# A change to a kernel

A Trainium2 kernel in raw Bass. Each change is traced through the code before it is run; then its result is given, and at the end why.

## The inputs

The reference program's inputs, by name, type and shape:

~~~text
L0_attn_x: float32 [16, 256, 128]
L0_attn_x_r: float32 [1, 1, 128]
L0_attn_x_w: float32 [1, 1, 128]
L0_attn_x_k: float32 [1, 1, 128]
L0_attn_x_v: float32 [1, 1, 128]
L0_attn_x_a: float32 [1, 1, 128]
L0_attn_x_g: float32 [1, 1, 128]
L0_attn_W_r: float32 [128, 128]
L0_attn_W_w: float32 [128, 128]
L0_attn_W_k: float32 [128, 128]
L0_attn_W_v: float32 [128, 128]
L0_attn_W_a: float32 [128, 128]
L0_attn_W_g: float32 [128, 128]
L0_attn_W_out: float32 [128, 128]
L0_attn_b_out: float32 [128]
L0_attn_gn_w: float32 [128]
L0_attn_gn_b: float32 [128]
L0_ffn_Wg: float32 [4, 128, 4]
L0_ffn_bg: float32 [4, 4]
L0_ffn_W1: float32 [4, 128, 512]
L0_ffn_b1: float32 [4, 512]
L0_ffn_W2: float32 [4, 512, 128]
L0_ffn_b2: float32 [4, 128]
~~~

## The kernel

This version passes the check below. Parts that the changes do not touch are left out, as marked.

~~~python
import numpy as np
import concourse.bass as bass
from concourse import mybir
from contextlib import ExitStack
D = 128
SEQS, LEN = 16, 256
TOK = SEQS * LEN
E, F, R = 4, 512, 4
FT = F // D
BLK = 512
NB = TOK // BLK
TPB = BLK // D
RP = 32
RT = BLK // RP
TURNS = R * NB
STEPS = TURNS * E
PASSES = TURNS // 2
GRP, GW = 16, 8
LN_EPS = 1e-5
GN_EPS = 0.00064
RSQRT_SEED = float(0x5F3759DF)
WARM_UP = 40
SPLIT_PASSES = 3
TAIL_PASS = PASSES - 3
DMA = 16
SPLITS = 5
QUADS = 4
def batch_of(k):
    return k if k < NB else NB + (k - NB) // QUADS
WG_AT = (QUADS - 1) * RP
P_R, P_W, P_K, P_V, P_A, P_G = range(6)
assert PASSES == SEQS and BLK == 2 * LEN
def mixer_gated_experts(nc, x, proj_t, mixes, wout_t, chan_vecs, wg, bg, w1, b1, w2, b2, cw_scratch, out):
    f32 = mybir.dt.float32
    f32r = mybir.dt.float32r
    i32 = mybir.dt.int32
    ALU = mybir.AluOpType
    ACT = mybir.ActivationFunctionType
    AX = mybir.AxisListType
    with ExitStack() as ctx:
        def sb(name, shape, dt=f32):
            return ctx.enter_context(nc.sbuf_tensor(name, shape, dt))
        def bank(name):
            return ctx.enter_context(nc.psum_tensor(name, [128, 512], f32))
        def sem(name):
            return ctx.enter_context(nc.semaphore(name))
        xn_t = sb("xn_t", [128, SEQS, LEN + 1])
        cur = sb("cur", [128, TOK])
# ... lines 49 to 61 left out
        ident = sb("ident", [128, 128])
# ... lines 63 to 65 left out
        tmp = sb("tmp", [128, 2, BLK])
# ... lines 67 to 94 left out
        th, o, xr = (sb(n, [128, 2, BLK]) for n in ("th", "o", "xr"))
# ... lines 96 to 103 left out
        rb = bank("r_bank")
        pb = bank("p_bank")
# ... lines 106 to 115 left out
        edge_zeroed, summed = sem("edge_zeroed"), sem("summed")
        cur_split = sem("cur_split")
        up_done = sem("up_done")
        gelu_done = sem("gelu_done")
        g_hi_done = sem("g_hi_done")
        g_lo_done = sem("g_lo_done")
        down_done = sem("down_done")
        combined = sem("combined")
        r_full, r_empty = sem("r_full"), sem("r_empty")
        p_full, p_empty = sem("p_full"), sem("p_empty")
        lgd_ready, lgth_ready = sem("lgd_ready"), sem("lgth_ready")
        cw_ready, cw_saved = sem("cw_ready"), sem("cw_saved")
        cwb_ready = [sem(f"cwb_ready{q}") for q in range(2)]
        xm_ready = sem("xm_ready")
        m_ready, mn_ready, go_ready = sem("m_ready"), sem("mn_ready"), sem("go_ready")
        dve_step = sem("dve_step")
        th_ready, z_ready = sem("th_ready"), sem("z_ready")
        x_again = [sem(f"x_again{q}") for q in range(2)]
        stored = [sem(f"stored{q}") for q in range(2)]
        def as_f32(ap):
            return ap.bitcast(f32)
        def norm_scale(engine, off, tiles):
            for c in tiles:
                h, t = c // TPB, c % TPB
                ins = engine.tensor_scalar(xn_st[:, h, t * D:(t + 1) * D], cur[:, off + c * D:off + (c + 1) * D],
                                           mean[:, c:c + 1], rstd[:, c:c + 1], ALU.subtract, ALU.mult)
                if t == TPB - 1:
                    ins.then_inc(xn_ready, 1)
        GATEW, SMALL, MIXW = 2, 4, 2
        J_RW, J_AG, J_KV, J_MIXED, J_MN, J_S = range(6)
        JOBS = 6
        def norming(i):
            return i < SPLIT_PASSES
        def ending(i):
            return i >= TAIL_PASS
        def routed(i):
            return SPLIT_PASSES <= i <= TAIL_PASS and i % 2 == 1
# ... lines 153 to 167 left out
        R_BEFORE = 3
# ... lines 169 to 172 left out
        r_jobs[PASSES - 1, "end_7"] = R_BEFORE + len(r_jobs)
        def end_job(b):
            i = TAIL_PASS + b // 2
            if i < PASSES:
                return r_jobs[i, "end_odd" if b % 2 else "end_even"]
            return r_jobs[PASSES - 1, f"end_{b}"]
        def splits_at(i, t):
            if norming(i):
                return {3: (2 * i + 2,), 7: (2 * i + 3,)}.get(t, ())
            if i == SPLIT_PASSES:
                return {1: (2 * i + 2, 2 * i + 3), 3: (2 * i + 4, 2 * i + 5)}.get(t, ())
            if i <= TAIL_PASS:
                return {1: (2 * i + 4,), 3: (2 * i + 5,)}.get(t, ())
            return ()
        block = ctx.enter_context(nc.Block())
        @block.sync
        def _(sp):
            def load_x(c):
                sp.dma_start(cur[:, c * BLK:(c + 1) * BLK].rearrange("p (t d) -> p t d", t=TPB),
                             x[c * BLK:(c + 1) * BLK, :].rearrange("(t p) d -> p t d", p=128)).then_inc(x_loaded[c], DMA)
            load_x(0)
            load_x(1)
            for e in range(E):
                sp.dma_start(w1_raw[:, e, :], w1[e]).then_inc(w1_loaded[e], DMA)
            sp.dma_start(w2_raw, w2.rearrange("e (t p) h -> p (e t) h", p=128)).then_inc(w2_loaded, DMA)
            sp.dma_start(b1_c[:, :], b1).then_inc(small_loaded, DMA)
            sp.dma_start(vec[:, :], chan_vecs).then_inc(small_loaded, DMA)
            sp.dma_start(mix[:, :], mixes).then_inc(small_loaded, DMA)
            sp.dma_start(b2_c[:, :], b2).then_inc(small_loaded, DMA)
            sp.dma_start(wo_raw, wout_t).then_inc(mixw_loaded, DMA)
            sp.dma_start(proj_raw, proj_t.rearrange("d (k j) -> d k j", k=6)).then_inc(mixw_loaded, DMA)
            for c in range(2, NB):
                load_x(c)
            def spread_gates(k):
                q, n = k % 2, batch_of(k)
                row = RP * (k % QUADS if k >= NB else 0)
                sp.wait_ge(cw_ready, n + 1)
                if k >= 2:
                    sp.wait_ge(combined, 2 + E * (k - 1))
                sp.dma_start(cw_scratch[q].rearrange("p c -> (p c)").rearrange("(e t c) -> t e c", e=E, t=RT),
                             cw[row:row + RT, n % 2, :].rearrange("t (e c) -> t e c", e=E)).then_inc(cw_saved, DMA)
                sp.wait_ge(cw_saved, DMA * (k + 1))
                sp.dma_start(cw_b[:, q, :],
                             cw_scratch[q].rearrange("p c -> (p c)").partition_broadcast(128)).then_inc(cwb_ready[q], DMA)
            def load_x_again(b):
                if b >= 2:
                    sp.wait_ge(r_empty, end_job(b - 2) + 1)
                sp.dma_start(xr[:, b % 2, :].rearrange("p (t d) -> p t d", t=TPB),
                             x[b * BLK:(b + 1) * BLK, :].rearrange("(t p) d -> p t d", p=128)).then_inc(x_again[b % 2], DMA)
            def store(b):
                sp.wait_ge(r_empty, end_job(b) + 1)
                sp.dma_start(out[b * BLK:(b + 1) * BLK, :].rearrange("(t p) d -> p t d", p=128),
                             o[:, b % 2, :].rearrange("p (t d) -> p t d", t=TPB)).then_inc(stored[b % 2], DMA)
            spread_gates(0)
            for i in range(TAIL_PASS):
                spread_gates(2 * i + 1)
                spread_gates(2 * i + 2)
            for i in range(TAIL_PASS, PASSES):
                b = 2 * (i - TAIL_PASS)
                load_x_again(b)
                load_x_again(b + 1)
                spread_gates(2 * i + 1)
                store(b)
                if i < PASSES - 1:
                    spread_gates(2 * i + 2)
                else:
                    load_x_again(NB - 2)
                store(b + 1)
            load_x_again(NB - 1)
            store(NB - 2)
            store(NB - 1)
            for q in range(2):
                sp.wait_ge(stored[q], DMA * (NB // 2))
        @block.gpsimd
        def _(pool):
            pool.memset(ident[:, :], 0.0).then_inc(made, 1)
            pool.memset(ahead[:, :, :, :], 0.0).then_inc(made, 1)
            pool.wait_ge(made, 2)
            pool.affine_select(out=ident[:, :], in_=ident[:, :], compare_op=ALU.not_equal, fill=1.0,
                               base=0, pattern=[[-1, 128]], channel_multiplier=1).then_inc(made, 1)
            pool.memset(cw_e[:, :, :], 0.0).then_inc(gates_padded, 1)
            pool.memset(xn_t[:, :, 0:1], 0.0).then_inc(edge_zeroed, 1)
            for e in range(E):
                pool.wait_ge(hi_split, e + 1)
                nc.gpsimd.tensor_tensor(w1_lo[:, e, :], w1_raw[:, e, :], as_f32(w1_hi[:, e, :]),
                                        ALU.subtract).then_inc(lo_split, 1)
            for e in range(E):
                h = slice(e * FT, (e + 1) * FT)
                pool.wait_ge(hi_split, E + e + 1)
                nc.gpsimd.tensor_tensor(w2_lo[:, h, :], w2_raw[:, h, :], as_f32(w2_hi[:, h, :]),
                                        ALU.subtract).then_inc(lo_split, 1)
            pool.wait_ge(hi_split, 2 * E + 2)
            nc.gpsimd.tensor_tensor(wo_lo[:, :], wo_raw, as_f32(wo_hi[:, :]), ALU.subtract).then_inc(lo_split, 1)
            nc.gpsimd.tensor_tensor(pj_lo[:, :, :], proj_raw, as_f32(pj_hi[:, :, :]), ALU.subtract).then_inc(lo_split, 1)
            for i in range(PASSES):
                for t in range(8):
                    s = 8 * i + t
                    if norming(i) and (1 if i > 0 else 3) <= t <= 4:
                        pool.wait_ge(rstd_ready, i + 2)
                        if t >= 3:
                            pool.wait_ge(xn_ready, 2 * i + 3)
                        norm_scale(nc.gpsimd, (i + 1) * (2 * BLK), (2 * t - 2, 2 * t - 1))
                    pool.wait_ge(combined, s + 3)
                    if s > 0:
                        pool.wait_ge(summed, DMA * s)
                    pool.dma_start(cur[:, s // E % NB * BLK:(s // E % NB + 1) * BLK], tmp[:, t % 2, :],
                                   accum_op=ALU.add).then_inc(summed, DMA)
        @block.scalar
        def _(act):
            act.dma_start(wg_c[:, :, :], wg.rearrange("d (r e) -> d r e", r=R)).then_inc(gate_loaded, DMA)
            act.dma_start(bg_b[:, :], bg.partition_broadcast(128)).then_inc(gate_loaded, DMA)
            act.wait_ge(made, 3)
            nc.scalar.activation(th[:, 0, 0:1], ident[:, 0:1], ACT.Gelu_apprx_tanh)
            for e in range(E):
                act.wait_ge(w1_loaded[e], DMA)
                nc.scalar.activation(w1_hi[:, e, :], w1_raw[:, e, :], ACT.Copy).then_inc(hi_split, 1)
            def router_tanh(k):
                n, p = batch_of(k), slice(0, RP if k < NB else QUADS * RP)
                act.wait_ge(lgd_ready, n + 1)
                nc.scalar.activation(lg_th[p, :], lg_d[p, :], ACT.Tanh).then_inc(lgth_ready, 1)
            def hidden(s1, e, gb, first=None, between=None):
                if first is not None:
                    first()
                if s1 == 0:
                    act.wait_ge(lo_split, E)
                else:
                    act.wait_ge(down_done, s1)
                for half in range(2):
                    for ft in (2 * half, 2 * half + 1):
                        act.wait_ge(up_done, 4 * s1 + ft + 1)
                        nc.scalar.activation(g[:, gb, ft * BLK:(ft + 1) * BLK], hb[ft][:, :], ACT.Gelu_apprx_tanh,
                                             bias=b1_c[:, e * FT + ft:e * FT + ft + 1]).then_inc(gelu_done, 1)
                    act.wait_ge(gelu_done, 4 * s1 + 2 * half + 2)
                    h = slice(half * FT * BLK // 2, (half + 1) * FT * BLK // 2)
                    nc.scalar.activation(g_hi[:, gb, h], g[:, gb, h], ACT.Copy).then_inc(g_hi_done, 1)
                    if half == 0 and between is not None:
                        between()
            def one_pass(i):
                def take_rw():
                    act.wait_ge(p_full, JOBS * i + J_RW + 1)
                    nc.scalar.activation(rw[:, :, :], pb[:, :].rearrange("p (a t) -> p a t", a=2), ACT.Tanh,
                                         scale=0.5).then_inc(p_empty, 1)
                def take_ag():
                    act.wait_ge(p_full, JOBS * i + J_AG + 1)
                    nc.scalar.activation(ag[:, :, :], pb[:, :].rearrange("p (a t) -> p a t", a=2), ACT.Tanh,
                                         scale=0.5).then_inc(p_empty, 1)
                def take_kv():
                    act.wait_ge(p_full, JOBS * i + J_KV + 1)
                    nc.scalar.activation(kv[:, 0, :], pb[:, 0:LEN], ACT.Tanh)
                    nc.scalar.activation(kv[:, 1, :], pb[:, LEN:2 * LEN], ACT.Copy).then_inc(p_empty, 1)
                def take_s():
                    act.wait_ge(p_full, JOBS * i + J_S + 1)
                    nc.scalar.activation(xn_t[:, i, 1:LEN + 1], pb[:, 0:LEN],
                                         ACT.Identity, bias=vec[:, 2:3]).then_inc(p_empty, 1)
                first = {1: take_rw, 2: take_ag, 3: take_kv, 7: take_s}
                between = {}
                if i <= SPLIT_PASSES:
                    between[2] = lambda: router_tanh(2 * i + 1)
                if norming(i) or routed(i):
                    between[6] = lambda: router_tanh(2 * i + 2)
                if ending(i):
                    b = 2 * (i - TAIL_PASS)
                    between[0] = lambda: end_tanh(b)
                    between[4] = lambda: end_tanh(b + 1)
                if i == PASSES - 1:
                    between[6] = lambda: end_tanh(NB - 2)
                for t in range(8):
                    if i == PASSES - 1 and t == 7:
                        take_s()
                    else:
                        hidden(8 * i + t + 1, (t + 1) % 4, (t + 1) % 2, first.get(t), between.get(t))
            def end_tanh(b):
                act.wait_ge(summed, DMA * (STEPS - E * (NB - b - 1)))
                if b >= 2:
                    act.wait_ge(r_full, end_job(b - 2) + 1)
                nc.scalar.activation(th[:, b % 2, :], cur[:, b * BLK:(b + 1) * BLK], ACT.Tanh,
                                     scale=0.5).then_inc(th_ready, 1)
            act.wait_ge(w2_loaded, DMA)
            for e in range(E):
                h = slice(e * FT, (e + 1) * FT)
                nc.scalar.activation(w2_hi[:, h, :], w2_raw[:, h, :], ACT.Copy).then_inc(hi_split, 1)
            act.wait_ge(mixw_loaded, DMA * MIXW)
            nc.scalar.activation(wo_hi[:, :], wo_raw, ACT.Copy).then_inc(hi_split, 1)
            nc.scalar.activation(pj_hi[:, :, :], proj_raw, ACT.Copy).then_inc(hi_split, 1)
            router_tanh(0)
            act.wait_ge(small_loaded, DMA * SMALL)
            hidden(0, 0, 0)
            act.wait_ge(lo_split, 2 * E)
            for i in range(PASSES):
                one_pass(i)
            end_tanh(NB - 1)
        @block.vector
        def _(dve):
            class Own:
                n = 0
            def link(ins):
                Own.n += 1
                ins.then_inc(dve_step, 1)
                dve.wait_ge(dve_step, Own.n)
            def inverse_root(v, n, out):
                a, b, t = y0[:, 0:n], y1[:, 0:n], yt[:, 0:n]
                link(nc.vector.tensor_scalar(a.bitcast(i32), v.bitcast(i32), -0.5, RSQRT_SEED, ALU.mult, ALU.add))
                for target in (b, a, out):
                    link(nc.vector.tensor_tensor(t, a, a, ALU.mult))
                    link(nc.vector.scalar_tensor_tensor(out=t, in0=t, scalar=-0.5, in1=v, op0=ALU.mult, op1=ALU.mult))
                    last = nc.vector.scalar_tensor_tensor(out=target, in0=t, scalar=1.5, in1=a, op0=ALU.add, op1=ALU.mult)
                    if target is not out:
                        link(last)
                    a = target
                return last
            def norm_stats(off, loaded=None):
                for t in range(2 * TPB):
                    if loaded is not None and t % TPB == 0:
                        dve.wait_ge(loaded[t // TPB], DMA)
                    last = nc.vector.bn_stats(stats[:, t, :], cur[:, off + t * D:off + (t + 1) * D])
                link(last)
                mean_a, sq_a, mean_b, sq_b = (stats[:, :, n] for n in (1, 2, 4, 5))
                nc.vector.tensor_tensor(mean[:, :], mean_a, mean_b, ALU.add)
                link(nc.vector.tensor_tensor(mdif[:, :], mean_a, mean_b, ALU.subtract))
                nc.vector.tensor_scalar(mean[:, :], mean[:, :], 0.5, None, ALU.mult)
                nc.vector.tensor_tensor(veps[:, :], sq_a, sq_b, ALU.add)
                link(nc.vector.tensor_tensor(mdif[:, :], mdif[:, :], mdif[:, :], ALU.mult))
                link(nc.vector.tensor_scalar(veps[:, :], veps[:, :], 1.0 / D, LN_EPS, ALU.mult, ALU.add))
                link(nc.vector.scalar_tensor_tensor(out=veps[:, :], in0=mdif[:, :], scalar=0.25, in1=veps[:, :],
                                                    op0=ALU.mult, op1=ALU.add))
            def norm_root():
                inverse_root(veps[:, :], 2 * TPB, rstd[:, :]).then_inc(rstd_ready, 1)
            def store_block(seq, off, job):
                dve.wait_ge(r_full, job + 1)
                dve.wait_ge(edge_zeroed, 1)
                xb = xn_t[:, seq:seq + 2, 1:LEN + 1]
                nc.vector.tensor_scalar(xb, rb[:, :].rearrange("p (b t) -> p b t", b=2), 1.0, None,
                                        ALU.mult).then_inc(r_empty, 1)
                dve.wait_ge(r_empty, job + 1)
                link(nc.vector.tensor_scalar(cur[:, off:off + BLK].rearrange("p (b t) -> p b t", b=2), xb, 1.0, None,
                                             ALU.mult))
            def split_cur(k):
                off, q = k % NB * BLK, k % SPLITS
                if k >= NB:
                    dve.wait_ge(summed, DMA * E * (k - NB + 1))
                if k >= SPLITS:
                    dve.wait_ge(up_done, E * FT * (k - SPLITS + 1))
                if k == 0 or k % NB == QUADS - 1 and k > NB:
                    nc.vector.tensor_scalar(wg_pad[:, WG_AT:WG_AT + 2 * E], as_f32(wg_hl[:, k // NB, :]), 1.0, None,
                                            ALU.mult)
                nc.vector.tensor_scalar(cur_hi[:, q, :], cur[:, off:off + BLK], 1.0, None, ALU.mult).then_inc(cur_split, 1)
                dve.wait_ge(cur_split, 2 * k + 1)
                nc.vector.tensor_tensor(cur_lo[:, q, :], cur[:, off:off + BLK], as_f32(cur_hi[:, q, :]),
                                        ALU.subtract).then_inc(cur_split, 1)
            def router_scores(k, job):
# ... lines 423 to 426 left out
                dve.wait_ge(r_full, job + 1)
                nc.vector.transpose(lgt[p, :, :].rearrange("p t c -> p (t c)"), rb[p, :]).then_inc(r_empty, 1)
                dve.wait_ge(r_empty, job + 1)
                link(nc.vector.tensor_tensor(l3, lgt[p, :, 0:E], lgt[p, :, E:2 * E], ALU.add))
                link(nc.vector.tensor_tensor(l3, l3, bg3, ALU.add))
# ... lines 432 to 444 left out
                nc.vector.scalar_tensor_tensor(out=lg_d[p, :].rearrange("p (t e) -> p t e", e=E),
                                               in0=sel_sum[p, :].unsqueeze(2).to_broadcast([rows, RT, E]), scalar=-0.5,
                                               in1=l3, op0=ALU.mult, op1=ALU.add).then_inc(lgd_ready, 1)
            def router_gates(k):
                n, p = batch_of(k), slice(0, RP if k < NB else QUADS * RP)
                dve.wait_ge(lgth_ready, n + 1)
                link(nc.vector.scalar_tensor_tensor(out=cw_e[p, :, 0:RT].rearrange("p e t -> p t e"),
                                                    in0=lg_th[p, :].rearrange("p (t e) -> p t e", e=E), scalar=1.0,
                                                    in1=half_sel[p, :].rearrange("p (t e) -> p t e", e=E),
                                                    op0=ALU.add, op1=ALU.mult))
                if n >= 2:
                    dve.wait_ge(cw_saved, DMA * (n - 1 if n < NB + 2 else NB + QUADS * (n - 1 - NB)))
                nc.vector.transpose(cw[p, n % 2, :], cw_e[p, :, :].rearrange("p e t -> p (e t)")).then_inc(cw_ready, 1)
            def g_low_part(s1, gb):
                for half in range(2):
                    dve.wait_ge(g_hi_done, 2 * s1 + half + 1)
                    h = slice(half * FT * BLK // 2, (half + 1) * FT * BLK // 2)
                    nc.vector.tensor_tensor(g_lo[:, gb, h], g[:, gb, h], as_f32(g_hi[:, gb, h]),
                                            ALU.subtract).then_inc(g_lo_done, 1)
            def combine(i, t):
                s, q, e = 8 * i + t, t // 4, t % 4
                dve.wait_ge(down_done, s + 2)
                if e == 0:
                    dve.wait_ge(cwb_ready[q], DMA * (i + 1))
                if s >= 2:
                    dve.wait_ge(summed, DMA * (s - 1))
                nc.vector.scalar_tensor_tensor(out=tmp[:, t % 2, :], in0=yb[t % 2][:, :], scalar=b2_c[:, e:e + 1],
                                               in1=cw_b[:, q, e * BLK:(e + 1) * BLK],
                                               op0=ALU.add, op1=ALU.mult).then_inc(combined, 1)
            norm_stats(0, x_loaded)
            norm_root()
            dve.wait_ge(rstd_ready, 1)
            norm_scale(nc.vector, 0, range(2 * TPB))
            dve.wait_ge(gate_loaded, DMA * GATEW)
            nc.vector.tensor_scalar(wg_hl[:, :, 0:E], wg_c[:, :, :], 1.0, None, ALU.mult).then_inc(wg_split, 1)
            dve.wait_ge(wg_split, 1)
            nc.vector.tensor_tensor(wg_hl[:, :, E:2 * E], wg_c[:, :, :], as_f32(wg_hl[:, :, 0:E]),
                                    ALU.subtract).then_inc(wg_split, 1)
            dve.wait_ge(wg_split, 2)
            dve.wait_ge(r_full, 1)
            nc.vector.tensor_scalar(cur[:, 0:BLK], rb[:, :], 1.0, None, ALU.mult).then_inc(r_empty, 1)
            dve.wait_ge(r_empty, 1)
            split_cur(0)
            dve.wait_ge(edge_zeroed, 1)
            nc.vector.tensor_scalar(xn_t[:, 0:2, 1:LEN + 1], cur[:, 0:BLK].rearrange("p (b t) -> p b t", b=2), 1.0,
# ... lines 490 to 495 left out
            nc.vector.tensor_scalar(gnw4[:, :], vec[:, 0:1], 0.25, None, ALU.mult)
            nc.vector.tensor_scalar(gnb2[:, :], vec[:, 1:2], 0.5, None, ALU.mult).then_inc(combined, 2)
            g_low_part(0, 0)
            store_block(2, BLK, 2)
# ... lines 500 to 504 left out
            def mixer_input(i, job, kinds):
                xs = xn_t[:, i, :]
                if job == 0:
                    link(nc.vector.tensor_tensor(xx[:, :], xs[:, 0:LEN], xs[:, 1:LEN + 1], ALU.subtract))
                else:
                    dve.wait_ge(xm_ready, 6 * i + 2 * job)
                for n, k in enumerate(kinds):
                    last = nc.vector.scalar_tensor_tensor(out=xm[:, n, :], in0=xx[:, :], scalar=mix[:, k:k + 1],
                                                          in1=xs[:, 1:LEN + 1], op0=ALU.mult, op1=ALU.add)
                link(last)
                b = job % 2
                if job == 2:
                    dve.wait_ge(p_full, JOBS * i + J_RW + 1)
                nc.vector.tensor_scalar(xm_hi[:, b, :, :], xm[:, :, :], 1.0, None, ALU.mult).then_inc(xm_ready, 1)
                dve.wait_ge(xm_ready, 6 * i + 2 * job + 1)
                nc.vector.tensor_tensor(xm_lo[:, b, :, :], xm[:, :, :], as_f32(xm_hi[:, b, :, :]),
                                        ALU.subtract).then_inc(xm_ready, 1)
            def mixer_scan(i):
                dve.wait_ge(p_empty, JOBS * i + J_KV + 1)
                nc.vector.tensor_scalar(dec[:, :], rw[:, 1, :], -0.5, 0.5, ALU.mult, ALU.add)
                link(nc.vector.scalar_tensor_tensor(out=uk[:, :], in0=ag[:, 0, :], scalar=1.0, in1=kv[:, 0, :],
                                                    op0=ALU.add, op1=ALU.mult))
                link(nc.vector.scalar_tensor_tensor(out=u[:, :], in0=uk[:, :], scalar=0.5, in1=kv[:, 1, :],
                                                    op0=ALU.mult, op1=ALU.mult))
                link(nc.vector.tensor_tensor_scan(st[:, :], dec[:, :], u[:, :], 0.0, ALU.mult, ALU.add))
                nc.vector.scalar_tensor_tensor(out=mixed[:, :], in0=rw[:, 0, :], scalar=1.0, in1=st[:, :],
                                               op0=ALU.add, op1=ALU.mult).then_inc(m_ready, 1)
            def mixer_norm(i):
                dve.wait_ge(p_full, JOBS * i + J_MIXED + 1)
                m3 = pb[:, 0:2 * D].rearrange("p (g c) -> p g c", c=GW)
                link(nc.vector.tensor_reduce(gsum[:, :], m3, AX.X, ALU.add))
                nc.vector.scalar_tensor_tensor(out=cen[:, :].rearrange("p (g c) -> p g c", c=GW),
                                               in0=gsum[:, :].unsqueeze(2).to_broadcast([128, 2 * GRP, GW]),
                                               scalar=-1.0 / GW, in1=m3, op0=ALU.mult, op1=ALU.add).then_inc(p_empty, 1)
                dve.wait_ge(p_empty, JOBS * i + J_MIXED + 1)
                link(nc.vector.tensor_tensor(sq[:, :], cen[:, :], cen[:, :], ALU.mult))
                link(nc.vector.tensor_reduce(gvar[:, :], sq[:, :].rearrange("p (g c) -> p g c", c=GW), AX.X, ALU.add))
                link(nc.vector.tensor_scalar(gvar[:, :], gvar[:, :], 1.0 / (4 * GW), GN_EPS, ALU.mult, ALU.add))
                link(inverse_root(gvar[:, :], 2 * GRP, rt[:, :]))
                nc.vector.tensor_tensor(mn[:, :].rearrange("p (g c) -> p g c", c=GW),
                                        cen[:, :].rearrange("p (g c) -> p g c", c=GW),
                                        rt[:, :].unsqueeze(2).to_broadcast([128, 2 * GRP, GW]),
                                        ALU.mult).then_inc(mn_ready, 1)
            def mixer_gate(i):
                dve.wait_ge(p_full, JOBS * i + J_MN + 1)
                nc.vector.tensor_scalar(gn[:, :], pb[:, 0:LEN], gnw4[:, :], gnb2[:, :], ALU.mult,
                                        ALU.add).then_inc(p_empty, 1)
                dve.wait_ge(p_empty, JOBS * i + J_MN + 1)
                link(nc.vector.scalar_tensor_tensor(out=gated[:, :], in0=ag[:, 1, :], scalar=1.0, in1=gn[:, :],
                                                    op0=ALU.add, op1=ALU.mult))
                nc.vector.tensor_scalar(go_hi[:, :], gated[:, :], 1.0, None, ALU.mult).then_inc(go_ready, 1)
                dve.wait_ge(go_ready, 2 * i + 1)
                nc.vector.tensor_tensor(go_lo[:, :], gated[:, :], as_f32(go_hi[:, :]), ALU.subtract).then_inc(go_ready, 1)
            def end_product(b):
                q = b % 2
                dve.wait_ge(th_ready, b + 1)
                link(nc.vector.scalar_tensor_tensor(out=th[:, q, :], in0=th[:, q, :], scalar=1.0,
                                                    in1=cur[:, b * BLK:(b + 1) * BLK], op0=ALU.add, op1=ALU.mult))
                nc.vector.scalar_tensor_tensor(out=z[:, q, :].rearrange("p (b t) -> p b t", b=2),
                                               in0=th[:, q, :].rearrange("p (b t) -> p b t", b=2), scalar=0.5,
                                               in1=xn_t[:, 2 * b:2 * b + 2, 1:LEN + 1], op0=ALU.mult,
                                               op1=ALU.mult).then_inc(z_ready, 1)
            def end_output(b, job):
                q = b % 2
                dve.wait_ge(r_full, job + 1)
                dve.wait_ge(x_again[q], DMA * (b // 2 + 1))
                if b >= 2:
                    dve.wait_ge(stored[q], DMA * (b // 2))
                nc.vector.tensor_tensor(o[:, q, :], rb[:, :], xr[:, q, :], ALU.add).then_inc(r_empty, 1)
            def one_pass(i):
                b = 2 * (i - TAIL_PASS)
                for t in range(8):
                    s = 8 * i + t
                    if t == 0:
                        mixer_input(i, 0, (P_R, P_W))
                        if i == 0:
                            norm_stats(2 * BLK)
                        elif norming(i):
                            norm_root()
                    elif t == 1:
                        mixer_input(i, 1, (P_A, P_G))
                        if ending(i):
                            end_product(b)
                    elif t == 2:
                        mixer_input(i, 2, (P_K, P_V))
                        if i == 0:
                            norm_root()
                            dve.wait_ge(rstd_ready, 2)
                            norm_scale(nc.vector, 2 * BLK, range(TPB))
                    elif t == 3:
                        if ending(i):
                            end_output(b, r_jobs[i, "end_even"])
                        mixer_scan(i)
                        if norming(i):
                            store_block(4 * i + 4, i * (2 * BLK) + 2 * BLK, r_jobs[i, "norm_even"])
                    elif t == 4:
                        mixer_norm(i)
                    elif t == 5:
                        if ending(i):
                            end_product(b + 1)
                    elif t == 6:
                        mixer_gate(i)
                        if i + 1 < SPLIT_PASSES:
                            dve.wait_ge(xn_ready, 2 * i + 4)
                            norm_stats((i + 2) * (2 * BLK))
                    elif t == 7:
                        if norming(i):
                            store_block(4 * i + 6, i * (2 * BLK) + 3 * BLK, r_jobs[i, "norm_odd"])
                        if ending(i):
                            end_output(b + 1, r_jobs[i, "end_odd"])
                        if i == PASSES - 1:
                            end_product(NB - 2)
                    for k in splits_at(i, t):
                        split_cur(k)
                    if s + 1 < STEPS:
                        g_low_part(s + 1, (t + 1) % 2)
                    if t == 1 and i <= SPLIT_PASSES:
                        router_scores(2 * i + 1, r_jobs[i, "logits_odd"])
                    elif t == 2 and i <= SPLIT_PASSES:
                        router_gates(2 * i + 1)
                    elif t == 5 and norming(i):
                        router_scores(2 * i + 2, r_jobs[i, "logits_even"])
                    elif t == 5 and routed(i):
                        router_scores(2 * i + 2, r_jobs[i, "logits_four"])
                    elif t == 6 and (norming(i) or routed(i)):
                        router_gates(2 * i + 2)
                    combine(i, t)
            for i in range(PASSES):
                one_pass(i)
            end_output(NB - 2, end_job(NB - 2))
            dve.wait_ge(p_empty, JOBS * PASSES)
            end_product(NB - 1)
            end_output(NB - 1, end_job(NB - 1))
        @block.tensor
        def _(pe):
            def mm3(out_ap, w_hi, w_lo, v_hi, v_lo, start=True, stop=True):
                nc.tensor.matmul(out_ap, w_hi, v_lo, start=start, stop=False)
                nc.tensor.matmul(out_ap, w_lo, v_hi, start=False, stop=False)
                return nc.tensor.matmul(out_ap, w_hi, v_hi, start=False, stop=stop)
            def turn(job, src, tiles, ready, count, first=False):
                pe.wait_ge(ready, count)
                if not first:
                    pe.wait_ge(r_empty, job)
                for t in range(tiles):
                    ins = nc.tensor.transpose(rb[:, t * D:(t + 1) * D], src[:, t * D:(t + 1) * D], ident[:, :])
                    if first and t == 0:
                        ins.then_inc(down_done, 1)
                ins.then_inc(r_full, 1)
            def turn_mixer(i, job, src, ready):
                pe.wait_ge(ready, i + 1)
                pe.wait_ge(p_empty, JOBS * i + job)
                for t in range(2):
                    ins = nc.tensor.transpose(pb[:, t * D:(t + 1) * D], src[:, t * D:(t + 1) * D], ident[:, :])
                ins.then_inc(p_full, 1)
            def up(s1, e, q, split):
                first = s1 == 0
                if split is not None:
                    pe.wait_ge(cur_split, split)
                for ft in range(FT):
                    if not first:
                        pe.wait_ge(gelu_done, 4 * s1 + ft - 3)
                    w = slice(ft * D, (ft + 1) * D)
                    mm3(hb[ft][:, :], w1_hi[:, e, w], w1_lo[:, e, w], cur_hi[:, q, :], cur_lo[:, q, :]).then_inc(up_done, 1)
            def down(s, e, b):
                pe.wait_ge(combined, s + 1)
                for ft in range(FT):
                    if ft % 2 == 0:
                        pe.wait_ge(g_hi_done, 2 * s + ft // 2 + 1)
                    hi = g_hi[:, b, ft * BLK:(ft + 1) * BLK]
                    nc.tensor.matmul(yb[b][:, :], w2_hi[:, e * FT + ft, :], hi, start=(ft == 0), stop=False)
                    nc.tensor.matmul(yb[b][:, :], w2_lo[:, e * FT + ft, :], hi, start=False, stop=False)
                for ft in range(FT):
                    if ft % 2 == 0:
                        pe.wait_ge(g_lo_done, 2 * s + ft // 2 + 1)
                    last = nc.tensor.matmul(yb[b][:, :], w2_hi[:, e * FT + ft, :], g_lo[:, b, ft * BLK:(ft + 1) * BLK],
                                            start=False, stop=(ft == FT - 1))
                last.then_inc(down_done, 1)
            def logits_one(k, job):
                pe.wait_ge(cur_split, 2 * (k + 1))
                pe.wait_ge(r_empty, job)
                w = wg_pad[:, WG_AT:WG_AT + 2 * E]
                nc.tensor.matmul(rb[0:2 * E, :], w, cur_lo[:, k % SPLITS, :], start=True, stop=False)
                nc.tensor.matmul(rb[0:2 * E, :], w, cur_hi[:, k % SPLITS, :], start=False, stop=True).then_inc(r_full, 1)
            def logits_four(k, job):
                pe.wait_ge(r_empty, job)
                for n in range(QUADS):
                    pe.wait_ge(cur_split, 2 * (k + n + 1))
                    w = wg_pad[:, WG_AT - RP * n:WG_AT - RP * n + 128]
                    q = (k + n) % SPLITS
                    nc.tensor.matmul(rb[:, :], w, cur_lo[:, q, :], start=(n == 0), stop=False)
                    last = nc.tensor.matmul(rb[:, :], w, cur_hi[:, q, :], start=False, stop=(n == QUADS - 1))
                last.then_inc(r_full, 1)
            def project(i, job, kinds):
                pe.wait_ge(xm_ready, 6 * i + 2 * job + 2)
                if job > 0:
                    pe.wait_ge(p_empty, JOBS * i + job)
                for n, k in enumerate(kinds):
                    last = mm3(pb[:, n * LEN:(n + 1) * LEN], pj_hi[:, k, :], pj_lo[:, k, :],
                               xm_hi[:, job % 2, n, :], xm_lo[:, job % 2, n, :])
                last.then_inc(p_full, 1)
            def one_pass(i):
                b = 2 * (i - TAIL_PASS)
                for t in range(8):
                    s1 = 8 * i + t + 1
                    if s1 < STEPS:
                        k = s1 // E
                        up(s1, s1 % E, k % SPLITS, 2 * (k + 1) if s1 % E == 0 else None)
                    if norming(i) and t == 3:
                        turn(r_jobs[i, "norm_even"], xn_st[:, 0, :], TPB, xn_ready, 2 * i + 3)
                    if norming(i) and t == 7:
                        turn(r_jobs[i, "norm_odd"], xn_st[:, 1, :], TPB, xn_ready, 2 * i + 4)
                    down(8 * i + t, t % 4, t % 2)
                    if t == 0:
                        if i <= SPLIT_PASSES:
                            logits_one(2 * i + 1, r_jobs[i, "logits_odd"])
                        project(i, 0, (P_R, P_W))
                    elif t == 1:
                        project(i, 1, (P_A, P_G))
                    elif t == 2:
                        project(i, 2, (P_K, P_V))
                        if ending(i):
                            turn(r_jobs[i, "end_even"], z[:, 0, :], TPB, z_ready, b + 1)
                    elif t == 3:
                        turn_mixer(i, J_MIXED, mixed, m_ready)
                    elif t == 4 and norming(i):
                        logits_one(2 * i + 2, r_jobs[i, "logits_even"])
                    elif t == 4 and routed(i):
                        logits_four(2 * i + 2, r_jobs[i, "logits_four"])
                    elif t == 5:
                        turn_mixer(i, J_MN, mn, mn_ready)
                    elif t == 6:
                        pe.wait_ge(go_ready, 2 * i + 2)
                        pe.wait_ge(p_empty, JOBS * i + J_S)
                        mm3(pb[:, 0:LEN], wo_hi[:, :], wo_lo[:, :], go_hi[:, :], go_lo[:, :]).then_inc(p_full, 1)
                        if ending(i):
                            turn(r_jobs[i, "end_odd"], z[:, 1, :], TPB, z_ready, b + 2)
                    elif t == 7 and i == PASSES - 1:
                        turn(r_jobs[i, "end_6"], z[:, 0, :], TPB, z_ready, NB - 1)
            pe.wait_ge(made, 3)
            for _ in range(WARM_UP):
                nc.tensor.transpose(pb[:, 0:D], ident[:, :], ident[:, :])
            turn(0, xn_st[:, 0, :], TPB, xn_ready, 1, first=True)
            logits_one(0, 1)
            pe.wait_ge(lo_split, 1)
            up(0, 0, 0, 2)
            turn(2, xn_st[:, 1, :], TPB, xn_ready, 2)
            pe.wait_ge(lo_split, 2 * E + 2)
            for i in range(PASSES):
                one_pass(i)
            turn(end_job(NB - 1), z[:, 1, :], TPB, z_ready, NB)
def kernel(**inputs):
    import concourse.bacc as _bacc
    from concourse.bass_utils import run_bass_kernel_spmd as _run
    a = {k: np.asarray(v) for k, v in inputs.items()}
    kinds = "rwkvag"
    host = {
        "x": a["L0_attn_x"].reshape(TOK, D),
        "proj_t": np.concatenate([a[f"L0_attn_W_{k}"].T for k in kinds], axis=1),
        "mixes": np.stack([a[f"L0_attn_x_{k}"].reshape(D) for k in kinds], axis=1),
        "wout_t": a["L0_attn_W_out"].T,
        "chan_vecs": np.stack([a["L0_attn_gn_w"], a["L0_attn_gn_b"], a["L0_attn_b_out"]], axis=1),
        "wg": a["L0_ffn_Wg"].transpose(1, 0, 2).reshape(D, R * E),
        "bg": a["L0_ffn_bg"].reshape(R * E),
        "w1": a["L0_ffn_W1"],
        "b1": a["L0_ffn_b1"].reshape(E * FT, D).T,
        "w2": a["L0_ffn_W2"],
        "b2": a["L0_ffn_b2"].T,
    }
    nc = _bacc.Bacc("TRN2", target_bir_lowering=False, num_devices=1)
    arrays, args = {}, []
    for name, v in host.items():
        v = np.ascontiguousarray(v)
        arrays[f"in_{name}"] = v
        args.append(nc.dram_tensor(f"in_{name}", v.shape, mybir.dt.from_np(v.dtype), kind="ExternalInput").ap())
    scratch = nc.dram_tensor("cw_scratch", (2, RP, RT * E), mybir.dt.float32, kind="Internal").ap()
    out = nc.dram_tensor("out_0", (TOK, D), mybir.dt.float32, kind="ExternalOutput").ap()
    mixer_gated_experts(nc, *args, scratch, out)
    r = _run(nc, [arrays], core_ids=[0])
    return r.results[0]["out_0"].reshape(SEQS, LEN, D)
~~~

## The check

Each version is built for the chip and then run in the instruction-level simulator with its race detector on. The run must end, and the outputs must be finite and agree with the reference within bounds. A version can fail by a data race, a semaphore race, a deadlock, NaN or inf, wrong values, a read of memory that it has not written, or a refusal by the build. The simulator fills memory that was never written with NaN and refuses most reads of bytes that still belong to an earlier tile. The race detector takes semaphore waits and drains, with what follows from them, as order. Queue order serves between TensorE's matmuls and transposes, except in the row-tile case below; on another engine it does not order a compute instruction's write after an earlier compute instruction's read, whatever the distance. It also counts as data races, when nothing orders them, two engines on one PSUM bank and 32-partition quadrant, reads included; two matmuls from different row tiles of one tiling mode into one bank and quadrant; and two Pool instructions in which different Q7 cores both read or both write the same 16 partitions, the cores being counted from each operand's start partition. A wait on an engine's compute instruction covers its earlier compute instructions. Most reads of SBUF or PSUM bytes last written under another tensor's name are refused, padding included.

## Change 1, to the kernel above

~~~diff
--- before.py
+++ after.py
@@ -22,6 +22,7 @@
 WARM_UP = 40
 SPLIT_PASSES = 3
 TAIL_PASS = PASSES - 3
+ADDED_BY_DVE = 2
 DMA = 16
 SPLITS = 5
 QUADS = 4
@@ -130,6 +131,9 @@
         m_ready, mn_ready, go_ready = sem("m_ready"), sem("mn_ready"), sem("go_ready")
         dve_step = sem("dve_step")
         th_ready, z_ready = sem("th_ready"), sem("z_ready")
+        added, scaled = sem("added"), sem("scaled")
+        half_turned, half_done = sem("half_turned"), sem("half_done")
+        last_stored = sem("last_stored")
         x_again = [sem(f"x_again{q}") for q in range(2)]
         stored = [sem(f"stored{q}") for q in range(2)]
         def as_f32(ap):
@@ -240,9 +244,12 @@
                 store(b + 1)
             load_x_again(NB - 1)
             store(NB - 2)
-            store(NB - 1)
-            for q in range(2):
-                sp.wait_ge(stored[q], DMA * (NB // 2))
+            sp.wait_ge(half_done, 1)
+            sp.dma_start(out[(NB - 1) * BLK:(NB - 1) * BLK + BLK // 2, :].rearrange("(t p) d -> p t d", p=128),
+                         o[:, 1, 0:BLK // 2].rearrange("p (t d) -> p t d", t=TPB // 2)).then_inc(last_stored, DMA)
+            sp.wait_ge(stored[0], DMA * (NB // 2))
+            sp.wait_ge(stored[1], DMA * (NB // 2 - 1))
+            sp.wait_ge(last_stored, 2 * DMA)
         @block.gpsimd
         def _(pool):
             pool.memset(ident[:, :], 0.0).then_inc(made, 1)
@@ -272,6 +279,8 @@
                         if t >= 3:
                             pool.wait_ge(xn_ready, 2 * i + 3)
                         norm_scale(nc.gpsimd, (i + 1) * (2 * BLK), (2 * t - 2, 2 * t - 1))
+                    if s >= STEPS - ADDED_BY_DVE:
+                        continue
                     pool.wait_ge(combined, s + 3)
                     if s > 0:
                         pool.wait_ge(summed, DMA * s)
@@ -342,7 +351,10 @@
                     else:
                         hidden(8 * i + t + 1, (t + 1) % 4, (t + 1) % 2, first.get(t), between.get(t))
             def end_tanh(b):
-                act.wait_ge(summed, DMA * (STEPS - E * (NB - b - 1)))
+                if b == NB - 1:
+                    act.wait_ge(added, ADDED_BY_DVE)
+                else:
+                    act.wait_ge(summed, DMA * (STEPS - E * (NB - b - 1)))
                 if b >= 2:
                     act.wait_ge(r_full, end_job(b - 2) + 1)
                 nc.scalar.activation(th[:, b % 2, :], cur[:, b * BLK:(b + 1) * BLK], ACT.Tanh,
@@ -361,6 +373,9 @@
             for i in range(PASSES):
                 one_pass(i)
             end_tanh(NB - 1)
+            act.wait_ge(half_done, 2)
+            act.dma_start(out[(NB - 1) * BLK + BLK // 2:NB * BLK, :].rearrange("(t p) d -> p t d", p=128),
+                          o[:, 1, BLK // 2:BLK].rearrange("p (t d) -> p t d", t=TPB // 2)).then_inc(last_stored, DMA)
         @block.vector
         def _(dve):
             class Own:
@@ -471,6 +486,13 @@
                 nc.vector.scalar_tensor_tensor(out=tmp[:, t % 2, :], in0=yb[t % 2][:, :], scalar=b2_c[:, e:e + 1],
                                                in1=cw_b[:, q, e * BLK:(e + 1) * BLK],
                                                op0=ALU.add, op1=ALU.mult).then_inc(combined, 1)
+                if s >= STEPS - ADDED_BY_DVE:
+                    last = cur[:, s // E % NB * BLK:(s // E % NB + 1) * BLK]
+                    dve.wait_ge(summed, DMA * (STEPS - ADDED_BY_DVE))
+                    dve.wait_ge(combined, s + 3)
+                    if s > STEPS - ADDED_BY_DVE:
+                        dve.wait_ge(added, s - STEPS + ADDED_BY_DVE)
+                    nc.vector.tensor_tensor(last, last, tmp[:, t % 2, :], ALU.add).then_inc(added, 1)
             norm_stats(0, x_loaded)
             norm_root()
             dve.wait_ge(rstd_ready, 1)
@@ -555,14 +577,22 @@
                 nc.vector.tensor_scalar(go_hi[:, :], gated[:, :], 1.0, None, ALU.mult).then_inc(go_ready, 1)
                 dve.wait_ge(go_ready, 2 * i + 1)
                 nc.vector.tensor_tensor(go_lo[:, :], gated[:, :], as_f32(go_hi[:, :]), ALU.subtract).then_inc(go_ready, 1)
+            def end_scaled(b):
+                sx = xn_t[:, 2 * b:2 * b + 2, 1:LEN + 1]
+                if b == NB - 1:
+                    dve.wait_ge(p_empty, JOBS * PASSES)
+                    dve.wait_ge(added, ADDED_BY_DVE)
+                else:
+                    dve.wait_ge(summed, DMA * (STEPS - E * (NB - b - 1)))
+                nc.vector.scalar_tensor_tensor(out=sx, in0=cur[:, b * BLK:(b + 1) * BLK].rearrange("p (b t) -> p b t", b=2),
+                                               scalar=0.5, in1=sx, op0=ALU.mult, op1=ALU.mult).then_inc(scaled, 1)
             def end_product(b):
                 q = b % 2
                 dve.wait_ge(th_ready, b + 1)
-                link(nc.vector.scalar_tensor_tensor(out=th[:, q, :], in0=th[:, q, :], scalar=1.0,
-                                                    in1=cur[:, b * BLK:(b + 1) * BLK], op0=ALU.add, op1=ALU.mult))
+                dve.wait_ge(scaled, b + 1)
                 nc.vector.scalar_tensor_tensor(out=z[:, q, :].rearrange("p (b t) -> p b t", b=2),
-                                               in0=th[:, q, :].rearrange("p (b t) -> p b t", b=2), scalar=0.5,
-                                               in1=xn_t[:, 2 * b:2 * b + 2, 1:LEN + 1], op0=ALU.mult,
+                                               in0=th[:, q, :].rearrange("p (b t) -> p b t", b=2), scalar=1.0,
+                                               in1=xn_t[:, 2 * b:2 * b + 2, 1:LEN + 1], op0=ALU.add,
                                                op1=ALU.mult).then_inc(z_ready, 1)
             def end_output(b, job):
                 q = b % 2
@@ -584,6 +614,7 @@
                     elif t == 1:
                         mixer_input(i, 1, (P_A, P_G))
                         if ending(i):
+                            end_scaled(b)
                             end_product(b)
                     elif t == 2:
                         mixer_input(i, 2, (P_K, P_V))
@@ -601,6 +632,7 @@
                         mixer_norm(i)
                     elif t == 5:
                         if ending(i):
+                            end_scaled(b + 1)
                             end_product(b + 1)
                     elif t == 6:
                         mixer_gate(i)
@@ -613,7 +645,7 @@
                         if ending(i):
                             end_output(b + 1, r_jobs[i, "end_odd"])
                         if i == PASSES - 1:
-                            end_product(NB - 2)
+                            end_scaled(NB - 2)
                     for k in splits_at(i, t):
                         split_cur(k)
                     if s + 1 < STEPS:
@@ -631,10 +663,17 @@
                     combine(i, t)
             for i in range(PASSES):
                 one_pass(i)
+            end_product(NB - 2)
+            end_scaled(NB - 1)
+            end_product(NB - 1)
             end_output(NB - 2, end_job(NB - 2))
-            dve.wait_ge(p_empty, JOBS * PASSES)
-            end_product(NB - 1)
-            end_output(NB - 1, end_job(NB - 1))
+            dve.wait_ge(x_again[(NB - 1) % 2], DMA * (NB // 2))
+            dve.wait_ge(stored[(NB - 1) % 2], DMA * (NB // 2 - 1))
+            for n in range(2):
+                h = slice(n * BLK // 2, (n + 1) * BLK // 2)
+                dve.wait_ge(half_turned, n + 1)
+                nc.vector.tensor_tensor(o[:, (NB - 1) % 2, h], rb[:, h], xr[:, (NB - 1) % 2, h],
+                                        ALU.add).then_inc(half_done, 1)
         @block.tensor
         def _(pe):
             def mm3(out_ap, w_hi, w_lo, v_hi, v_lo, start=True, stop=True):
@@ -751,7 +790,12 @@
             pe.wait_ge(lo_split, 2 * E + 2)
             for i in range(PASSES):
                 one_pass(i)
-            turn(end_job(NB - 1), z[:, 1, :], TPB, z_ready, NB)
+            pe.wait_ge(z_ready, NB)
+            pe.wait_ge(r_empty, end_job(NB - 1))
+            for t in range(TPB):
+                ins = nc.tensor.transpose(rb[:, t * D:(t + 1) * D], z[:, 1, t * D:(t + 1) * D], ident[:, :])
+                if t % 2 == 1:
+                    ins.then_inc(half_turned, 1)
 def kernel(**inputs):
     import concourse.bacc as _bacc
     from concourse.bass_utils import run_bass_kernel_spmd as _run
~~~

### Trace

1. Hunks, in order.
- `ADDED_BY_DVE = 2`; new semaphores `added`, `scaled`, `half_turned`, `half_done`, `last_stored`.
- SP: `store(7)` becomes a store of `o[:, 1, 0:256]` behind `half_done`; final waits changed.
- Pool: steps 126 and 127 issue no accumulating DMA, so `summed` ends lower.
- ACT: `end_tanh(7)` waits on `added`; a new DMA of `o[:, 1, 256:512]`.
- DVE `combine`: adds `tmp` into `cur` for s = 126, 127.
- DVE: new `end_scaled` writes `xn_t` in place; `end_product` no longer writes `th` or reads `cur`.
- DVE order: `end_scaled` before each `end_product`; `end_product(6)` moves past the loop; block 7's output is done in halves from `rb`.
- PE: the last `turn` is unrolled, with `half_turned` after t = 1 and t = 3; its `r_full` increment is gone.

2. Constants. TOK = 4096, NB = 8, TPB = 4, TURNS = 32, STEPS = 128, PASSES = 16, TAIL_PASS = 13. The passes 13, 14, 15 end blocks (0, 1), (2, 3), (4, 5); blocks 6 and 7 follow in pass 15 and after it.

3. Can every wait on `summed` still be met? Pool now issues DMAs for s = 0..125, so the final value is 16·126 = 2016.
- `combine`: `DMA * (s - 1)` is 16·125 at s = 126 and 16·126 at s = 127. Both are reachable.
- New wait `DMA * (STEPS - ADDED_BY_DVE)` = 2016. DMA 125 needs `combined` ≥ 128, which is given by combine 125 (2 at the start plus 126 increments).
- `end_tanh(b)` and `end_scaled(b)`: 16·(128 − 4(7 − b)) is 16·100 at b = 0, 16·112 at b = 3, 16·124 at b = 6. Block 7 takes the `added` branch.
- `split_cur`: the largest k is 2·13 + 5 = 31, needing 16·4·24.
Pool waits for `summed` ≥ 16·s before DMA s, so only one accumulate is in flight and each multiple of 16 names one DMA. The highest demand equals the highest supply, 2016.

4. The DVE adds. For s = 126 and 127, `s // E % NB` = 31 % 8 = 7, so `last` is `cur[:, 3584:4096]`. The earlier accumulates into block 7 in this turn are s = 124, 125, covered by `summed` ≥ 2016. The read of `tmp[:, t % 2, :]` follows `dve.wait_ge(combined, s + 3)`: 129, then 130, the counts reached by that step's own write. At s = 127 the wait `added` ≥ 1 orders the second add after the first. `tmp[:, 1]` is rewritten at s = 127 after DMA 125 read it, which the wait on 2016 covers. All operands are fp32 SBUF from partition 0.

5. `end_scaled` overwrites `xn_t[:, 2b:2b+2, 1:257]`. Who wrote and read those bytes before?
- Last writer: ACT's `take_s` of passes 2b and 2b + 1.
- b = 0..5 need passes up to 1, 3 (pass 13), 5, 7 (pass 14), 9, 11 (pass 15); b = 6 needs passes 12, 13, at pass 15. In each later pass DVE has waited `p_empty` ≥ 6i + J_KV + 1 in `mixer_scan`, a count above 6j + 6 for every earlier pass j.
- b = 7 needs passes 14 and 15: `dve.wait_ge(p_empty, JOBS * PASSES)` = 96 is the last `take_s`.
- Earlier readers, on DVE: `mixer_input` of those passes, closed by `link(last)`, and for b ≥ 1 the copy into `cur` in `store_block`, closed by its own `link`.
No `mixer_input` still to come reads a scaled sequence: pass 13 scales 0..3, pass 14 scales 4..7, pass 15 scales 8..13, and 14, 15 are scaled after the loop.

6. Values. Before: z = ((th + 1)·cur)·0.5·xn. After: sx = (cur·0.5)·xn and z = (th + 1)·sx. The product is the same up to rounding. `dve.wait_ge(scaled, b + 1)` orders the read of sx, and the calls run b = 0..7 in order, so the count matches.

7. Reuse of `th` and `z`. ACT rewrites `th[:, q]` after `r_full` ≥ `end_job(b - 2) + 1`; that turn waited on `z_ready` from `end_product(b - 2)`, the reader of `th`. For `z[:, 0]` at b = 6, the PE read for block 4 is covered by `end_output(4)` at t = 3 of pass 15. For `z[:, 1]` at b = 7, `end_output(5)` at t = 7 covers block 5's read. Both slots are free when written.

8. Does the new tail order deadlock?
- PE at pass 15, t = 7: `down(127)` needs `combined` ≥ 128, then the `end_6` turn waits for `z_ready` ≥ 7.
- DVE: combine 127 needs `down_done` ≥ 129, given before that turn. `end_product(6)` needs `th_ready` ≥ 7 from ACT at t = 6, which does not depend on anything later.
- `end_scaled(7)` needs `take_s`, which needs PE's t = 6 `mm3`. `end_product(7)` needs `end_tanh(7)`: `added` ≥ 2 and block 5's `r_full`.
- `end_output(6)` gives the `r_empty` count that PE's last turn waits for. Part of the `r_jobs` table is left out; the printed old code used the same `end_job(NB - 1)` index for this wait.
- `x_again[1]` ≥ 64 counts blocks 1, 3, 5, 7. `stored[1]` ≥ 48 counts 1, 3, 5. `stored[0]` ≥ 64 counts 0, 2, 4, 6. `last_stored` ≥ 32 counts both half stores.
- The dropped `r_full` increment was awaited only by `end_output(7)`, which is also removed.
No cycle appears among the printed waits.

9. The half hand-over in `rb`. `rb = bank("r_bank")` is `[128, 512]` fp32, 2048 bytes per partition: one whole bank.
- PE t = 0 writes columns 0..127 and t = 1 writes 128..255, raising `half_turned` to 1. Then t = 2 writes 256..383 and t = 3 writes 384..511, raising it to 2. No wait stands between t = 1 and t = 2.
- DVE n = 0 waits `half_turned` ≥ 1 and reads `rb[:, 0:256]` on all 128 partitions.
Is that read ordered against transposes t = 2 and t = 3? They are not before it, since the wait is for 1 and only t = 1 and earlier are covered. They are not after it either: PE's only waits, `z_ready` ≥ 8 and `r_empty`, come before t = 0, and PE never waits on `half_done`. The other DVE waits, on `x_again` and `stored`, hang on SP's DMAs and earlier blocks. The columns are disjoint, but the Trainium skill, in "PSUM — Partial Sum Buffer", states that a different address in the same bank and quadrant still collides. The check counts two engines on one bank and quadrant as a data race. Here all four quadrants are shared. The n = 1 read follows `half_turned` ≥ 2 and is ordered.

10. The two half stores. `o[:, 1, 0:256]` is read after `half_done` ≥ 1 and `o[:, 1, 256:512]` after `half_done` ≥ 2; both increments come from DVE, in order. The DRAM rows 3584..3839 and 3840..4095 are disjoint. `last_stored` has two sources but is awaited only at the full 32. The writes to `o[:, 1]` follow block 5's store through `stored[1]` ≥ 48.

11. Weighing. Steps 3 to 8 and 10 close on printed lines, and the arithmetic is unchanged. Step 9 does not close: the DVE read of `rb[:, 0:256]` and the TensorE writes to `rb[:, 256:512]` have no order between them on any schedule. The run should reach the tail and then be stopped by the race detector for a PSUM bank conflict on `r_bank`.

Verdict before the run: it fails with a data race (chance of passing: 4 in 100).

### Result

The version failed with a data race.

~~~text
PsumBankConflict: PSUM bank conflict (core 0): DVE READ(r_bank) and the earlier PE WRITE(r_bank) both use PSUM bank 6, partitions 0-31, and nothing orders them: the earlier instruction is PE instruction #3640 and engine DVE is only synchronized with PE instructions through #3638.
Prior Instruction I-10591 :  PE Matmult out=[dt.float32@r_bank_set+384:[[512, 128], [1, 128]]] in=[dt.float32@ident_set:[[128, 128], [1, 128]], dt.float32@th_set+896:[[1024, 128], [1, 128]]] start_tensor_calc=True stop_tensor_calc=True is_transpose=True tile_size=(128, 128) tile_position=(0, 0)  update:S[half_turned]++1
Current Instruction I-5511 : DVE TensorTensor wait:S[half_turned]>=1 out=[dt.float32@o_set+512:[[1024, 128], [1, 256]]] in=[dt.float32@r_bank_set:[[512, 128], [1, 256]], dt.float32@xr_set+512:[[1024, 128], [1, 256]]] op=AluOpType.add  update:S[half_done]++1
~~~

## Trying a fix

Step 9 found this. PE #3640, at `r_bank_set+384`, is the t = 3 transpose. The DVE read waits for `half_turned` ≥ 1, which synchronizes only through #3638, t = 1. The second half needs another bank; `pb` is idle by then, and both hand-overs survive.

~~~diff
--- before.py
+++ after.py
@@ -673,5 +673,5 @@
                 h = slice(n * BLK // 2, (n + 1) * BLK // 2)
                 dve.wait_ge(half_turned, n + 1)
-                nc.vector.tensor_tensor(o[:, (NB - 1) % 2, h], rb[:, h], xr[:, (NB - 1) % 2, h],
+                nc.vector.tensor_tensor(o[:, (NB - 1) % 2, h], (rb, pb)[n][:, 0:BLK // 2], xr[:, (NB - 1) % 2, h],
                                         ALU.add).then_inc(half_done, 1)
         @block.tensor
@@ -794,5 +794,6 @@
             pe.wait_ge(r_empty, end_job(NB - 1))
             for t in range(TPB):
-                ins = nc.tensor.transpose(rb[:, t * D:(t + 1) * D], z[:, 1, t * D:(t + 1) * D], ident[:, :])
+                ins = nc.tensor.transpose((rb, pb)[t // 2][:, t % 2 * D:(t % 2 + 1) * D],
+                                          z[:, 1, t * D:(t + 1) * D], ident[:, :])
                 if t % 2 == 1:
                     ins.then_inc(half_turned, 1)
~~~

After `half_turned` ≥ 1, PE writes only `pb` while DVE reads `rb`; the `pb` read waits for 2. The reuse of `pb` is ordered: the last `take_s` raises `p_empty` to 96, DVE waits for that before `end_scaled(NB - 1)`, and PE waits for `z_ready` ≥ 8. No count changes, and both sides use columns 0 to 255. The remaining risk is a fault in the tail hidden behind this one, such as the split stores. Chance of passing: 93 in 100.

The patched version passed the check.

The patched version passed, so no further fault showed in the tail that the race detector sees; it was not run on a chip. The patch cures the fault: the later transposes leave the bank that DVE is reading, and no wait is added. It keeps both half hand-overs and both half stores. Its cost is a second bank, `pb`, whose reuse rests on the chain through `p_empty` and `z_ready`.

## Why change 1 failed

Two engines on one bank and quadrant need an order even on disjoint columns: the check says so, and so does the Trainium skill's "PSUM — Partial Sum Buffer". Before the change, `turn` raised `r_full` only on its last transpose and `end_output` waited for it. A chip would be harmed where the accesses overlap: that page reports `PSUM_COLLISION`, status 1004 and mostly wrong reads (not run).

The trace in hindsight. Step 9 decided it, naming the pair that the message reports. One omission and one slip did not touch the outcome. Step 8: "`down(127)` needs `combined` ≥ 128" is true but is not its whole condition; it also waits for `g_hi_done` and `g_lo_done` up to 256. Steps 1 and 7 take `z` and `th` for separate memory, but the message shows the transpose of `z[:, 1, 384:512]` reading `th_set+896`, so `z` lies in `th` and step 1's "`end_product` no longer writes `th`" is false. ACT's wait on `r_full` for block b - 2 still orders its rewrite after PE's read. Step 8 rested on the left-out `r_jobs` lines, and its claim about the dropped `r_full` increment covers printed lines only. The patched version keeps the `end_job(NB - 1)` wait and leaves that increment out, and its pass settles both doubts for the simulator.

To carry over. When a PSUM hand-over is split so that a reader starts after part of the TensorE writes, check whether the remaining writes land in the same bank and quadrant. Disjoint columns do not separate them. Another bank or other quadrants do, and so do waits that put the read after the last of those writes, or the remaining writes after the read.
